# First full version of a fused layer (double LayerNorm, per-token linear attention over heads, MLP, top-2 dense MoE) in raw Bass, with register-counted semaphores and a software pipeline over 16 tiles

A Trainium2 kernel in raw Bass, reviewed for correctness before it was run.

## The reference

~~~python
import numpy as np
import jax
import jax.numpy as jnp
def _softmax(x, axis=-1):
    return jax.nn.softmax(x, axis=axis)
def _gelu(x):
    return jax.nn.gelu(x, approximate=True)
def _silu(x):
    return jax.nn.silu(x)
def _sigmoid(x):
    return jax.nn.sigmoid(x)
def _layernorm(x, axis=-1, eps=1e-05):
    m = jnp.mean(x, axis=axis, keepdims=True)
    v = jnp.var(x, axis=axis, keepdims=True)
    return (x - m) / jnp.sqrt(v + eps)
def _scatter_add(tgt, idx, src, axis=0):
    return tgt.at[idx].add(src)
def _segment_sum(src, seg, n):
    return jax.ops.segment_sum(src, seg, n)
kernel_name = 'mk_seq_preln_d1_jaxref_r4_b1bb38'
def setup_inputs(seed: int=0):
    np.random.seed(seed)
    _w = jnp.asarray
    def _L0_attn_setup():
        import jax, jax.numpy as jnp
        import numpy as np
        B, N, D, H = (4, 1024, 256, 16)
        HD = D // H
        MLP = 4 * D
        def _ln(x, w, b):
            m = x.mean(-1, keepdims=True)
            v = x.var(-1, keepdims=True)
            return (x - m) / jnp.sqrt(v + 1e-05) * w + b
        key = jax.random.key(seed)
        ks = jax.random.split(key, 12)
        s = 1.0 / np.sqrt(D)
        sm = 1.0 / np.sqrt(MLP)
        return {'q_x': jax.random.normal(ks[0], (B, N, D), jnp.float32), 'ln1_w': jnp.ones((D,), jnp.float32), 'ln1_b': jnp.zeros((D,), jnp.float32), 'wq': jax.random.normal(ks[1], (D, D), jnp.float32) * s, 'bq': jnp.zeros((D,), jnp.float32), 'wk': jax.random.normal(ks[2], (D, D), jnp.float32) * s, 'bk': jnp.zeros((D,), jnp.float32), 'wv': jax.random.normal(ks[3], (D, D), jnp.float32) * s, 'bv': jnp.zeros((D,), jnp.float32), 'wo': jax.random.normal(ks[4], (D, D), jnp.float32) * s, 'bo': jnp.zeros((D,), jnp.float32), 'ln2_w': jnp.ones((D,), jnp.float32), 'ln2_b': jnp.zeros((D,), jnp.float32), 'fc_w': jax.random.normal(ks[5], (D, MLP), jnp.float32) * s, 'fc_b': jnp.zeros((MLP,), jnp.float32), 'proj_w': jax.random.normal(ks[6], (MLP, D), jnp.float32) * sm, 'proj_b': jnp.zeros((D,), jnp.float32)}
    _L0_attn_in = _L0_attn_setup()
    def _L0_ffn_setup():
        import jax, jax.numpy as jnp
        import numpy as np
        NEG_INF = -1e+30
        K = 2
        key = jax.random.key(seed)
        ks = jax.random.split(key, 5)
        B, S, D, O, E = (8, 512, 256, 256, 8)
        scale = 1.0 / np.sqrt(D)
        return {'x': jax.random.normal(ks[0], (B, S, D), dtype=jnp.float32), 'gate_w': jax.random.normal(ks[1], (E, D), dtype=jnp.float32) * scale, 'gate_b': jnp.zeros((E,), dtype=jnp.float32), 'expert_w': jax.random.normal(ks[2], (E, O, D), dtype=jnp.float32) * scale, 'expert_b': jnp.zeros((E, O), dtype=jnp.float32)}
    _L0_ffn_in = _L0_ffn_setup()
    _d = {'L0_attn_q_x': _L0_attn_in['q_x'], 'L0_attn_ln1_w': _L0_attn_in['ln1_w'], 'L0_attn_ln1_b': _L0_attn_in['ln1_b'], 'L0_attn_wq': _L0_attn_in['wq'], 'L0_attn_bq': _L0_attn_in['bq'], 'L0_attn_wk': _L0_attn_in['wk'], 'L0_attn_bk': _L0_attn_in['bk'], 'L0_attn_wv': _L0_attn_in['wv'], 'L0_attn_bv': _L0_attn_in['bv'], 'L0_attn_wo': _L0_attn_in['wo'], 'L0_attn_bo': _L0_attn_in['bo'], 'L0_attn_ln2_w': _L0_attn_in['ln2_w'], 'L0_attn_ln2_b': _L0_attn_in['ln2_b'], 'L0_attn_fc_w': _L0_attn_in['fc_w'], 'L0_attn_fc_b': _L0_attn_in['fc_b'], 'L0_attn_proj_w': _L0_attn_in['proj_w'], 'L0_attn_proj_b': _L0_attn_in['proj_b'], 'L0_ffn_gate_w': _L0_ffn_in['gate_w'], 'L0_ffn_gate_b': _L0_ffn_in['gate_b'], 'L0_ffn_expert_w': _L0_ffn_in['expert_w'], 'L0_ffn_expert_b': _L0_ffn_in['expert_b']}
    _x0 = _d['L0_attn_q_x']
    _d['L0_attn_q_x'] = jax.random.normal(jax.random.fold_in(jax.random.key(seed), 1), (4, 2048, 256), dtype=_x0.dtype)
    del _x0
    return _d
def reference(L0_attn_q_x, L0_attn_ln1_w, L0_attn_ln1_b, L0_attn_wq, L0_attn_bq, L0_attn_wk, L0_attn_bk, L0_attn_wv, L0_attn_bv, L0_attn_wo, L0_attn_bo, L0_attn_ln2_w, L0_attn_ln2_b, L0_attn_fc_w, L0_attn_fc_b, L0_attn_proj_w, L0_attn_proj_b, L0_ffn_gate_w, L0_ffn_gate_b, L0_ffn_expert_w, L0_ffn_expert_b):
    def _L0_attn_ref(q_x, ln1_w, ln1_b, wq, bq, wk, bk, wv, bv, wo, bo, ln2_w, ln2_b, fc_w, fc_b, proj_w, proj_b):
        import jax, jax.numpy as jnp
        import numpy as np
        B, N, D, H = (4, 1024, 256, 16)
        HD = D // H
        MLP = 4 * D
        def _ln(x, w, b):
            m = x.mean(-1, keepdims=True)
            v = x.var(-1, keepdims=True)
            return (x - m) / jnp.sqrt(v + 1e-05) * w + b
        b, n, c = q_x.shape
        xn = _ln(q_x, ln1_w, ln1_b)
        q = (xn @ wq + bq).reshape(b, n, H, HD).transpose(0, 2, 1, 3)
        k = (xn @ wk + bk).reshape(b, n, H, HD).transpose(0, 2, 1, 3)
        v = (xn @ wv + bv).reshape(b, n, H, HD).transpose(0, 2, 1, 3)
        fq = jax.nn.elu(q) + 1.0
        fk = jax.nn.elu(k) + 1.0
        kv = jnp.einsum('bhnd,bhne->bnde', fk, v)
        qkv = jnp.einsum('bhnd,bnde->bhne', fq, kv)
        k_sum = fk.sum(axis=1)
        qk = jnp.einsum('bhnd,bnd->bhn', fq, k_sum)
        attn = qkv / (qk[..., None] + 1e-06)
        attn = attn.transpose(0, 2, 1, 3).reshape(b, n, c)
        attn = attn @ wo + bo
        x = q_x + attn
        h = _ln(x, ln2_w, ln2_b)
        h = jax.nn.gelu(h @ fc_w + fc_b, approximate=False)
        return x + (h @ proj_w + proj_b)
    def _L0_ffn_ref(x, gate_w, gate_b, expert_w, expert_b):
        import jax, jax.numpy as jnp
        import numpy as np
        NEG_INF = -1e+30
        K = 2
        pooled = x.mean(axis=1)
        logits = pooled @ gate_w.T + gate_b
        topk_vals, _ = jax.lax.top_k(logits, K)
        min_topk = topk_vals[:, -1:]
        masked = jnp.where(logits < min_topk, -jnp.inf, logits)
        gates = jax.nn.softmax(masked, axis=-1)
        expert_out = jax.nn.gelu(jnp.einsum('bsd,eod->beso', x, expert_w) + expert_b[None, :, None, :], approximate=False)
        return jnp.einsum('be,beso->bso', gates, expert_out)
    x = L0_attn_q_x
    x = x + _L0_attn_ref(_layernorm(x, axis=-1), L0_attn_ln1_w, L0_attn_ln1_b, L0_attn_wq, L0_attn_bq, L0_attn_wk, L0_attn_bk, L0_attn_wv, L0_attn_bv, L0_attn_wo, L0_attn_bo, L0_attn_ln2_w, L0_attn_ln2_b, L0_attn_fc_w, L0_attn_fc_b, L0_attn_proj_w, L0_attn_proj_b)
    x = x + _L0_ffn_ref(_layernorm(x, axis=-1), L0_ffn_gate_w, L0_ffn_gate_b, L0_ffn_expert_w, L0_ffn_expert_b)
    return x
_drawn_inputs = setup_inputs
def setup_inputs(seed=0):
    import zlib
    import numpy as np
    out = dict(_drawn_inputs(seed))
    spreads = {'L0_attn_ln1_w': (1.0, 0.2),
     'L0_attn_ln1_b': (0.0, 0.672),
     'L0_attn_bq': (0.0, 0.8),
     'L0_attn_bk': (0.0, 0.8),
     'L0_attn_bv': (0.0, 0.591),
     'L0_attn_bo': (0.0, 0.1),
     'L0_attn_ln2_w': (1.0, 0.2),
     'L0_attn_ln2_b': (0.0, 0.1),
     'L0_attn_fc_b': (0.0, 0.1),
     'L0_attn_proj_b': (0.0, 0.1),
     'L0_ffn_gate_b': (0.0, 0.1),
     'L0_ffn_expert_b': (0.0, 0.35)}
    factors = {'L0_attn_wq': 3.303}
    for name, (base, spread) in spreads.items():
        noise = np.random.default_rng([zlib.crc32(name.encode()), seed]).standard_normal(out[name].shape)
        drawn = base * np.exp(spread * noise) if base else spread * noise
        out[name] = jnp.asarray(drawn.astype(out[name].dtype))
    for name, factor in factors.items():
        out[name] = (out[name] * factor).astype(out[name].dtype)
    return out
~~~

## The kernel

A first version; none has passed the check yet.

The kernel computes the whole layer in fp32 over sixteen 512-token tiles. It is a software pipeline of stages (L, D1, D2, B, A1, A2, C, E, F, G) that every engine walks in the same order inside its own hardware loops. The semaphore targets taken from `at` come from one table, `INC`, so each such wait is a base count plus loop index times rate. Per-token attention over heads becomes masked 64x64 score blocks for groups of four tokens, with the head layout changed through DRAM scratch, and both LayerNorm affine terms are folded into the weights. Large buffers are shared (`qd`/`kd` in `hid`, `nd` in `ot`, `out_sb`/`acc`/`ge` in `feat`) so that everything stays in SBUF.

~~~python
import numpy as np
from contextlib import ExitStack
import concourse.bass as bass
from concourse import mybir
BATCH, SEQ, D = 4, 2048, 256
H, HD = 16, 16
MLP = 4 * D
E = 8
P = 128
NC = D // P
NM = MLP // P
T = 512
SUB = T // P
TILES = BATCH * SEQ // T
PER_BATCH = SEQ // T
RING = 4
NQ = 4
QT = T // NQ
TB = 4
GG = QT // TB
RG = 8
ROUNDS = GG // RG
EPS = 1e-5
DEN_EPS = 1e-6
LAG = {"L": 0, "D1": 0, "D2": 0, "B": 1, "A1": 2, "A2": 2, "C": 2, "E": 2, "F": 6}
FULL = ["L", "A1", "F", "A2", "B", "D1", "C", "D2", "E"]
INC = {
    "pt_full0": {"P": 1, "D2": 1, "B": 2, "C": 1, "E": 1, "F": 1, "G": 1},
    "pt_free0": {"P": 1, "D2": 1, "B": 2, "C": 1, "E": 1, "F": 1, "G": 1},
    "pt_full1": {"D2": 1, "B": 2, "C": 1, "E": 1, "F": 1},
    "pt_free1": {"D2": 1, "B": 2, "C": 1, "E": 1, "F": 1},
    "pq_full0": {"D2": 3, "B": 2, "A2": 1, "C": 5, "F": E},
    "pq_free0": {"D2": 3, "B": 2, "A2": 1, "C": 5, "F": E},
    "pq_full1": {"D2": 3, "B": 2, "A2": 1, "C": 5, "F": E},
    "pq_free1": {"D2": 3, "B": 2, "A2": 1, "C": 5, "F": E},
    "ps_full0": {"B": 4}, "ps_free0": {"B": 4},
    "ps_full1": {"B": 4}, "ps_free1": {"B": 4},
    "x_in": {"L": 16},
    "var_ready": {"D1": 1, "A2": 1, "C": 1},
    "rstd_ready": {"D1": 1, "A2": 1, "C": 1},
    "xhat_ready": {"D1": 1},
    "exp_ready": {"D2": 4},
    "feat_ready": {"D2": 4},
    "q_out": {"D2": 16}, "k_out": {"D2": 16}, "v_out": {"D2": 16},
    "q_in": {"D2": 64}, "k_in": {"D2": 64}, "v_in": {"D2": 128},
    "nd_out": {"B": 128}, "nd_in": {"B": 32},
    "attnT_ready": {"A1": 1},
    "y_ready": {"A2": 1}, "yb_ready": {"A2": 1}, "s_ready": {"A2": 1},
    "h_ready": {"A2": 1},
    "z_ready": {"C": 1},
    "pool_ready": {"G": 1}, "logit_ready": {"G": 1}, "gexp_ready": {"G": 1},
    "acc_ready": {"F": 2 * E},
    "out_stored": {"F": 16},
    "dve_chain": {"D1": 2, "A1": 2, "A2": 2, "C": 2, "G": 7},
    "pool_chain": {"A2": 1},
}
class Place:
    def __init__(self, stage, i, base, rates):
        self.stage, self.i, self.base, self.rates = stage, i, base, rates
        self.t = i - LAG[stage] if stage in LAG else None
    def at(self, name, more=0):
        value = self.base.get(name, 0) + more
        for index, rate in self.rates:
            if rate.get(name, 0):
                value = index * rate[name] + value
        return value
def total(stages):
    out = {}
    for name, by in INC.items():
        out[name] = sum(by.get(s, 0) for s in stages)
    return out
def plus(a, b, times=1):
    return {k: a.get(k, 0) + times * b.get(k, 0) for k in INC}
def walk(eng, run):
    base = total(["P"])
    def stages(names, i, rates):
        nonlocal base
        for s in names:
            run(Place(s, i, base, rates))
            base = plus(base, total([s]))
    def loop(lo, hi, names):
        nonlocal base
        rate = total(names)
        at = base
        with eng.Fori(0, hi - lo) as k:
            stages(names, k + lo, [(k, rate)])
        base = plus(at, rate, hi - lo)
    def drop(*out):
        return [s for s in FULL if s not in out]
    stages(["L", "D1", "D2"], 0, [])
    stages(["L", "B", "D1", "D2"], 1, [])
    loop(2, 6, drop("F"))
    at, rate, epoch = base, total(FULL), plus(total(["G"]), total(FULL), PER_BATCH)
    with eng.Fori(0, 2) as e:
        stages(["G"], 0, [(e, epoch)])
        with eng.Fori(0, PER_BATCH) as k:
            stages(FULL, e * PER_BATCH + k + 6, [(e, epoch), (k, rate)])
    base = plus(at, epoch, 2)
    stages(["G"], 0, [])
    loop(14, 16, FULL)
    stages(drop("L", "D1", "D2"), 16, [])
    stages(drop("L", "B", "D1", "D2"), 17, [])
    stages(["G"], 0, [])
    loop(18, 22, ["F"])
def build(nc, x, wqkv, wo, fcw, pjw, gw, ew, cols, rows, ident_d, mask_d, out):
    f32 = mybir.dt.float32
    ALU = mybir.AluOpType
    ACT = mybir.ActivationFunctionType
    AX = mybir.AxisListType.X
    ctx = ExitStack()
    with ctx:
        def sb(name, shape):
            return ctx.enter_context(nc.sbuf_tensor(name, shape, f32))
        def sem(name):
            return ctx.enter_context(nc.semaphore(name))
        w_qkv = sb("w_qkv", [P, 3, NC, D])
        w_o = sb("w_o", [P, NC, D])
        w_fc = sb("w_fc", [P, NC, MLP])
        w_pj = sb("w_pj", [P, NM, D])
        w_g = sb("w_g", [P, NC, E])
        w_e = sb("w_e", [P, E, NC, D])
        NCOL = 2 * 4 + 3 * NC + NM + E * NC
        col = sb("col", [P, NCOL])
        ln1w, ln1b, ln2w, ln2b = (col[:, NC * n:NC * (n + 1)] for n in range(4))
        b_qkv = col[:, 8:8 + 3 * NC]
        b_fc = col[:, 8 + 3 * NC:8 + 3 * NC + NM]
        b_e = col[:, 8 + 3 * NC + NM:NCOL]
        row = sb("row", [P, 2 * D + E])
        ident = sb("ident", [P, P])
        mask = sb("mask", [P, TB * H])
        mhalf = sb("mhalf", [P, 2 * SUB])
        x_sb = sb("x_sb", [P, RING, SUB, D])
        x2_sb = sb("x2_sb", [P, RING, SUB, D])
        zT = sb("zT", [P, RING, NC, T])
        pooled = sb("pooled", [P, NC, RING])
        mv1 = sb("mv1", [P, RING, SUB, 2])
        rs1 = sb("rs1", [P, RING, 2, SUB])
        stat = sb("stat", [P, SUB, 6])
        mv = sb("mv", [P, SUB, 2])
        var2 = sb("var2", [P, 2, SUB])
        rs = sb("rs", [P, SUB])
        xhat = sb("xhat", [P, SUB, D])
        hn = sb("hn", [P, SUB, D])
        z = sb("z", [P, SUB, D])
        xhT = sb("xhT", [P, NC, T])
        hT = sb("hT", [P, NC, T])
        expb = sb("expb", [P, 2, T])
        relub = sb("relub", [P, 2, T])
        feat = sb("feat", [P, 3, NC, T])
        out_sb = feat[:, 0].rearrange("p c t -> p (c t)").rearrange("p (s d) -> p s d", d=D)
        acc = feat[:, 1]
        ge = feat[:, 2]
        hid = sb("hid", [P, NM, T])
        qd = hid[:, 0:4].rearrange("p a b -> p (a b)").rearrange("p (h t) -> p h t", t=QT)
        kd = hid[:, 4:8].rearrange("p a b -> p (a b)").rearrange("p (h t) -> p h t", t=QT)
        vd = sb("vd", [P, 2, H, QT // 2])
        vb = sb("vb", [P, 2 * GG, 64])
        am = sb("am", [P, 2, 2, RG * 64])
        ot = sb("ot", [P, H, QT])
        nd = ot[:, :, :].rearrange("p h t -> p (h t)").rearrange("p (n c t) -> p n c t", n=2, c=NC)
        attnT = sb("attnT", [P, NC, T])
        x1 = sb("x1", [P, SUB, D])
        s_sb = sb("s_sb", [P, SUB, D])
        pb128 = sb("pb128", [P, NC, P])
        held_at = sb("held_at", [P, 1])
        g8 = sb("g8", [P, 6, E])
        gs = sb("gs", [P, 4])
        pt = [ctx.enter_context(nc.psum_tensor(f"pt{n}", [P, 512], f32)) for n in range(2)]
        pq = [ctx.enter_context(nc.psum_tensor(f"pq{n}", [P, 512], f32)) for n in range(2)]
        ps = [[ctx.enter_context(nc.psum_tensor(f"ps{n}{p}", [P, 512], f32)) for p in range(2)] for n in range(2)]
        qkv_dram = [nc.dram_tensor(f"scratch_{n}", (D, T), f32, kind="Internal").ap() for n in "qkv"]
        nd_dram = nc.dram_tensor("scratch_nd", (2, D, T), f32, kind="Internal").ap()
        S = {name: sem(name) for name in INC}
        w_in = [sem(f"w_in{n}") for n in range(10)]
        fold_done = sem("fold_done")
        const_done = sem("const_done")
        x_t = x.rearrange("(n s p) d -> n p s d", s=SUB, p=P)
        out_t = out.rearrange("(n s p) d -> n p s d", s=SUB, p=P)
        block = ctx.enter_context(nc.Block())
        held = sem("held")
        def waiter(eng, own=False):
            def wait(name, value):
                if not isinstance(value, int) or value > 0:
                    eng.wait_ge(S[name], value)
                    if own and not isinstance(value, int):
                        eng.sem_inc(held, 1)
            return wait
        @block.sync
        def _(sp):
            wait = waiter(sp, own=True)
            for n, (dst, src) in enumerate([
                (ident[:, :], ident_d), (col[:, :], cols), (w_qkv[:, :, :, :], wqkv), (row[:, :], rows),
                (mask[:, :], mask_d), (w_fc[:, :, :], fcw), (w_o[:, :, :], wo), (w_pj[:, :, :], pjw),
                (w_g[:, :, :], gw), (w_e[:, :, :, :], ew),
            ]):
                sp.dma_start(dst, src).then_inc(w_in[n], 16)
            def run(p):
                at = p.at
                if p.stage == "L":
                    wait("xhat_ready", at("xhat_ready"))
                    sp.dma_start(x_sb[:, p.t % RING], x_t[p.t]).then_inc(S["x_in"], 16)
                if p.stage == "D2":
                    for n, c in enumerate("qkv"):
                        wait(f"{c}_in", at(f"{c}_in"))
                        if n < 2:
                            wait("feat_ready", at("feat_ready", 2 * n + 2))
                        else:
                            for b in range(2):
                                wait(f"pq_free{b}", at(f"pq_free{b}", 3))
                        sp.dma_start(qkv_dram[n].rearrange("(c p) t -> p c t", p=P),
                                     feat[:, n]).then_inc(S[f"{c}_out"], 16)
                    wait("pq_full1", at("pq_full1"))
                    for n, (c, dst) in enumerate((("q", qd), ("k", kd))):
                        wait(f"{c}_out", at(f"{c}_out", 16))
                        src = qkv_dram[n].rearrange("(h d) t -> d h t", d=HD)
                        for q in range(NQ):
                            sp.dma_start(dst[32 * q:32 * q + HD], src[:, :, QT * q:QT * (q + 1)]).then_inc(S[f"{c}_in"], 16)
                    wait("v_out", at("v_out", 16))
                    if isinstance(p.t, int) and p.t == 0:
                        sp.wait_ge(const_done, 5)
                    for j in range(NQ):
                        src = qkv_dram[2].rearrange("(h d) (p b j t) -> p j b d h t", d=HD, p=2, b=2, j=2)
                        for b in range(2):
                            sp.dma_start(vd[32 * j:32 * j + HD, b], src[j // 2, j % 2, b]).then_inc(S["v_in"], 16)
                if p.stage == "B":
                    for b in range(2):
                        wait(f"pq_free{b}", at(f"pq_free{b}", ROUNDS // 2))
                    for q in range(NQ):
                        for n in range(2):
                            sp.dma_start(nd_dram[n].rearrange("(h e) t -> e h t", e=HD)[:, :, QT * q:QT * (q + 1)],
                                         ot[32 * q + HD * n:32 * q + HD * (n + 1)]).then_inc(S["nd_out"], 16)
                    wait("nd_out", at("nd_out", 128))
                    for n in range(2):
                        sp.dma_start(nd[:, n], nd_dram[n].rearrange("(c p) t -> p c t", p=P)).then_inc(S["nd_in"], 16)
                if p.stage == "F":
                    for u in range(2):
                        wait(f"pt_free{u}", at(f"pt_free{u}", 1))
                    sp.dma_start(out_t[p.t], out_sb).then_inc(S["out_stored"], 16)
            walk(sp, run)
            sp.wait_ge(S["out_stored"], 16 * TILES)
        @block.gpsimd
        def _(pool):
            wait = waiter(pool)
            nc.gpsimd.memset(mhalf[:, :], -0.5).then_inc(const_done, 1)
            nc.gpsimd.memset(vd[:, :, :, :], 0.0).then_inc(const_done, 1)
            nc.gpsimd.memset(vb[:, :, :], 0.0).then_inc(const_done, 1)
            pool.wait_ge(const_done, 3)
            nc.gpsimd.memset(vb[0:64, :, HD:2 * HD], 1.0).then_inc(const_done, 1)
            nc.gpsimd.memset(vb[64:128, :, 32 + HD:32 + 2 * HD], 1.0).then_inc(const_done, 1)
            pool.wait_ge(const_done, 5)
            pool.wait_ge(w_in[3], 16)
            def rows_of(lo):
                return row[:, lo:lo + D].unsqueeze(1).broadcast_to([P, SUB, D])
            def run(p):
                at = p.at
                if p.stage == "D1":
                    wait("var_ready", at("var_ready", 1))
                    nc.gpsimd.tensor_tensor(rs1[:, p.t % RING], var2[:, :, :],
                                            mhalf[:, :].rearrange("p (a s) -> p a s", a=2), ALU.pow).then_inc(S["rstd_ready"], 1)
                if p.stage == "A2":
                    wait("xhat_ready", at("xhat_ready"))
                    nc.gpsimd.tensor_tensor(s_sb[:, :, :], x_sb[:, p.t % RING], rows_of(D), ALU.add).then_inc(S["pool_chain"], 1)
                    wait("y_ready", at("y_ready", 1))
                    nc.gpsimd.tensor_tensor(x1[:, :, :], x1[:, :, :], rows_of(0), ALU.add).then_inc(S["yb_ready"], 1)
                    wait("var_ready", at("var_ready", 1))
                    nc.gpsimd.tensor_tensor(rs[:, :], var2[:, 0], mhalf[:, 0:SUB], ALU.pow).then_inc(S["rstd_ready"], 1)
                    for u in range(2):
                        wait(f"pq_free{u}", at(f"pq_free{u}", 1))
                    wait("pool_chain", at("pool_chain", 1))
                    nc.gpsimd.tensor_tensor(s_sb[:, :, :], s_sb[:, :, :], x1[:, :, :], ALU.add).then_inc(S["s_ready"], 1)
                if p.stage == "C":
                    wait("var_ready", at("var_ready", 1))
                    nc.gpsimd.tensor_tensor(rs[:, :], var2[:, 0], mhalf[:, 0:SUB], ALU.pow).then_inc(S["rstd_ready"], 1)
            walk(pool, run)
        @block.scalar
        def _(act):
            wait = waiter(act)
            act.wait_ge(fold_done, 1)
            def run(p):
                at = p.at
                if p.stage == "D2":
                    for c in range(NC):
                        wait(f"pt_full{c}", at(f"pt_full{c}", 1))
                        nc.scalar.activation(xhT[:, c], pt[c][:, :], ACT.Identity).then_inc(S[f"pt_free{c}"], 1)
                    wait("acc_ready", at("acc_ready"))
                    for j in range(3 * NC):
                        wait(f"pq_full{j % 2}", at(f"pq_full{j % 2}", j // 2 + 1))
                        if j < 2 * NC:
                            wait("feat_ready", at("feat_ready", max(j - 1, 0)))
                            nc.scalar.activation(expb[:, j % 2], pq[j % 2][:, :], ACT.Exp,
                                                 bias=b_qkv[:, j:j + 1]).then_inc(S["exp_ready"], 1)
                        else:
                            if j == 2 * NC:
                                wait("v_out", at("v_out"))
                            dst = feat[:, 2, j % 2].rearrange("p (q j t g) -> p j q t g", q=NQ, j=2, t=TB)
                            src = pq[j % 2][:, :].rearrange("p (q t j g) -> p j q t g", q=NQ, j=2, t=TB)
                            for half in range(2):
                                last = nc.scalar.activation(dst[:, half], src[:, half], ACT.Identity,
                                                            bias=b_qkv[:, j:j + 1])
                            last.then_inc(S[f"pq_free{j % 2}"], 1)
                if p.stage == "B":
                    if isinstance(p.t, int) and p.t == 0:
                        act.wait_ge(const_done, 5)
                    for u in range(4):
                        wait(f"pt_full{u % 2}", at(f"pt_full{u % 2}", u // 2 + 1))
                        src = pt[u % 2][:, :].rearrange("p (g j e) -> p j g e", g=4, j=NQ)
                        dst = vb[:, :, :].rearrange("p (j g) e -> p j g e", j=NQ)[:, :, 4 * u:4 * u + 4]
                        for b in range(2):
                            last = nc.scalar.activation(dst[64 * b:64 * b + 64, :, :, 32 * b:32 * b + HD],
                                                        src[64 * b:64 * b + 64, :, :, 0:HD], ACT.Identity)
                        last.then_inc(S[f"pt_free{u % 2}"], 1)
                    wait("attnT_ready", at("attnT_ready"))
                    for r in range(ROUNDS):
                        wait(f"pq_full{r % 2}", at(f"pq_full{r % 2}", r // 2 + 1))
                        dst = ot[:, :, :].rearrange("p h (t g) -> p g h t", t=TB)[:, RG * r:RG * (r + 1)]
                        src = pq[r % 2][:, :].rearrange("p (g h t) -> p g h t", g=RG, h=H)
                        nc.scalar.activation(dst, src, ACT.Identity).then_inc(S[f"pq_free{r % 2}"], 1)
                if p.stage == "C":
                    for c in range(NC):
                        wait(f"pt_full{c}", at(f"pt_full{c}", 1))
                        nc.scalar.activation(hT[:, c], pt[c][:, :], ACT.Identity).then_inc(S[f"pt_free{c}"], 1)
                    for m in range(NM):
                        wait(f"pq_full{m % 2}", at(f"pq_full{m % 2}", m // 2 + 1))
                        nc.scalar.activation(hid[:, m], pq[m % 2][:, :], ACT.Gelu,
                                             bias=b_fc[:, m:m + 1]).then_inc(S[f"pq_free{m % 2}"], 1)
                if p.stage == "E":
                    for c in range(NC):
                        wait(f"pt_full{c}", at(f"pt_full{c}", 1))
                        nc.scalar.activation(zT[:, p.t % RING, c], pt[c][:, :], ACT.Identity,
                                             accum_out=pooled[:, c, bass.ds(p.t % RING, 1)]).then_inc(S[f"pt_free{c}"], 1)
                if p.stage == "G":
                    wait("logit_ready", at("logit_ready", 1))
                    nc.scalar.activation(g8[:, 3], g8[:, 2], ACT.Exp).then_inc(S["gexp_ready"], 1)
                if p.stage == "F":
                    wait("v_out", at("v_out"))
                    for j in range(2 * E):
                        wait(f"pq_full{j % 2}", at(f"pq_full{j % 2}", j // 2 + 1))
                        wait("acc_ready", at("acc_ready", max(j - 1, 0)))
                        nc.scalar.activation(ge[:, j % 2], pq[j % 2][:, :], ACT.Gelu,
                                             bias=b_e[:, j:j + 1]).then_inc(S[f"pq_free{j % 2}"], 1)
            walk(act, run)
        @block.vector
        def _(dve):
            wait = waiter(dve)
            dve.wait_ge(w_in[1], 16)
            dve.wait_ge(S["pt_full0"], 1)
            nc.vector.tensor_tensor(col[:, 8:8 + 3 * NC + NM], col[:, 8:8 + 3 * NC + NM],
                                    pt[0][:, 0:3 * NC + NM], ALU.add).then_inc(S["pt_free0"], 1)
            for n in range(3):
                for c in range(NC):
                    nc.vector.tensor_scalar(w_qkv[:, n, c], w_qkv[:, n, c], ln1w[:, c:c + 1], None, ALU.mult)
            for c in range(NC):
                last = nc.vector.tensor_scalar(w_fc[:, c], w_fc[:, c], ln2w[:, c:c + 1], None, ALU.mult)
            last.then_inc(fold_done, 1)
            dve.wait_ge(w_in[3], 16)
            dve.wait_ge(w_in[4], 16)
            dve.wait_ge(const_done, 5)
            def run(p):
                at = p.at
                links = [0]
                def link(ins):
                    links[0] += 1
                    ins.then_inc(S["dve_chain"], 1)
                    wait("dve_chain", at("dve_chain", links[0]))
                def transposed():
                    wait("pt_free0", at("pt_free0"))
                    wait("pt_free1", at("pt_free1"))
                def hold():
                    nc.vector.memset(held_at[:, :], 0.0)
                def stats(src, into):
                    hold()
                    for s in range(SUB):
                        last = nc.vector.bn_stats(stat[:, s], src[:, s])
                    link(last)
                    hold()
                    for s in range(SUB):
                        last = nc.vector.bn_aggr(into[:, s], stat[:, s])
                    link(last)
                def normed(dst, src, mean, rstd):
                    for s in range(SUB):
                        last = nc.vector.tensor_scalar(dst[:, s], src[:, s], mean(s), rstd(s), ALU.subtract, ALU.mult)
                    return last
                if p.stage in ("D1", "A2"):
                    slot = p.t % RING
                    m1 = mv1[:, slot]
                    r1 = rs1[:, slot]
                if p.stage == "D1":
                    wait("x_in", at("x_in"))
                    stats(x_sb[:, slot], mv)
                    nc.vector.tensor_copy(m1, mv[:, :, :])
                    nc.vector.tensor_scalar(var2[:, 0], mv[:, :, 1], 1.0 + EPS, EPS * EPS, ALU.mult, ALU.add)
                    nc.vector.tensor_scalar(var2[:, 1], mv[:, :, 1], EPS, None, ALU.add).then_inc(S["var_ready"], 1)
                    wait("rstd_ready", at("rstd_ready", 1))
                    transposed()
                    normed(xhat, x_sb[:, slot], lambda s: m1[:, s, 0:1], lambda s: r1[:, 0, s:s + 1]).then_inc(S["xhat_ready"], 1)
                if p.stage == "D2":
                    wait("out_stored", at("out_stored"))
                    for j in range(2 * NC):
                        if j % NC == 0:
                            c = "qk"[j // NC]
                            wait(f"{c}_out", at(f"{c}_out"))
                        wait("exp_ready", at("exp_ready", j + 1))
                        nc.vector.tensor_scalar(relub[:, j % 2], pq[j % 2][:, :], b_qkv[:, j:j + 1], 0.0,
                                                ALU.add, ALU.max).then_inc(S[f"pq_free{j % 2}"], 1)
                        wait(f"pq_free{j % 2}", at(f"pq_free{j % 2}", j // 2 + 1))
                        nc.vector.scalar_tensor_tensor(feat[:, j // NC, j % NC], expb[:, j % 2], 1.0, relub[:, j % 2],
                                                       ALU.min, ALU.add).then_inc(S["feat_ready"], 1)
                if p.stage == "B":
                    for r in range(ROUNDS):
                        if r >= 2:
                            wait(f"pq_full{r % 2}", at(f"pq_full{r % 2}", (r - 2) // 2 + 1))
                        for h in range(2):
                            wait(f"ps_full{r % 2}", at(f"ps_full{r % 2}", 2 * (r // 2) + h + 1))
                            nc.vector.tensor_tensor(am[:, r % 2, h].rearrange("p (g n) -> p g n", g=RG),
                                                    ps[r % 2][h][:, :].rearrange("p (g n) -> p g n", g=RG),
                                                    mask[:, :].unsqueeze(1).broadcast_to([P, RG, TB * H]),
                                                    ALU.mult).then_inc(S[f"ps_free{r % 2}"], 1)
                if p.stage == "A1":
                    wait("nd_in", at("nd_in"))
                    link(nc.vector.tensor_scalar(nd[:, 1], nd[:, 1], DEN_EPS, None, ALU.add))
                    link(nc.vector.reciprocal(nd[:, 1], nd[:, 1]))
                    nc.vector.tensor_tensor(attnT[:, :, :], nd[:, 0], nd[:, 1], ALU.mult).then_inc(S["attnT_ready"], 1)
                if p.stage == "A2":
                    wait("s_ready", at("s_ready"))
                    normed(x1, x_sb[:, slot], lambda s: m1[:, s, 0:1], lambda s: r1[:, 1, s:s + 1]).then_inc(S["y_ready"], 1)
                    wait("yb_ready", at("yb_ready", 1))
                    for u in range(2):
                        wait(f"pq_full{u}", at(f"pq_full{u}", 1))
                        o = x1[:, 2 * u:2 * u + 2].rearrange("p s d -> p (s d)")
                        nc.vector.tensor_tensor(o, o, pq[u][:, :], ALU.add).then_inc(S[f"pq_free{u}"], 1)
                    wait("pq_free1", at("pq_free1", 1))
                    stats(x1, mv)
                    nc.vector.tensor_scalar(var2[:, 0], mv[:, :, 1], EPS, None, ALU.add).then_inc(S["var_ready"], 1)
                    wait("rstd_ready", at("rstd_ready", 1))
                    transposed()
                    normed(hn, x1, lambda s: mv[:, s, 0:1], lambda s: rs[:, s:s + 1]).then_inc(S["h_ready"], 1)
                if p.stage == "C":
                    wait("s_ready", at("s_ready"))
                    x2 = x2_sb[:, p.t % RING]
                    for u in range(2):
                        wait(f"pq_full{u}", at(f"pq_full{u}", 5))
                        nc.vector.tensor_tensor(x2[:, 2 * u:2 * u + 2], pq[u][:, :].rearrange("p (s d) -> p s d", d=D),
                                                s_sb[:, 2 * u:2 * u + 2], ALU.add).then_inc(S[f"pq_free{u}"], 1)
                    wait("pq_free1", at("pq_free1", 5))
                    stats(x2, mv)
                    nc.vector.tensor_scalar(var2[:, 0], mv[:, :, 1], EPS, None, ALU.add).then_inc(S["var_ready"], 1)
                    wait("rstd_ready", at("rstd_ready", 1))
                    transposed()
                    normed(z, x2, lambda s: mv[:, s, 0:1], lambda s: rs[:, s:s + 1]).then_inc(S["z_ready"], 1)
                if p.stage == "G":
                    transposed()
                    link(nc.vector.reduce_sum(gs[:, 0:NC], pooled[:, :, :], AX))
                    for c in range(NC):
                        last = nc.vector.tensor_copy(pb128[:, c], gs[:, c:c + 1].broadcast_to([P, P]))
                    last.then_inc(S["pool_ready"], 1)
                    wait("pt_full0", at("pt_full0", 1))
                    link(nc.vector.scalar_tensor_tensor(g8[:, 0], pt[0][:, 0:E], 1.0 / SEQ, row[:, 2 * D:2 * D + E],
                                                        ALU.mult, ALU.add))
                    hold()
                    link(nc.vector.max(g8[:, 1], g8[:, 0]))
                    nc.vector.tensor_scalar(g8[:, 2], g8[:, 0], g8[:, 1, 0:1], None, ALU.subtract).then_inc(S["logit_ready"], 1)
                    link(nc.vector.tensor_scalar(g8[:, 4], g8[:, 0], g8[:, 1, 1:2], None, ALU.is_ge))
                    wait("gexp_ready", at("gexp_ready", 1))
                    link(nc.vector.tensor_tensor(g8[:, 3], g8[:, 3], g8[:, 4], ALU.mult))
                    link(nc.vector.reduce_sum(gs[:, 2:3], g8[:, 3], AX))
                    link(nc.vector.reciprocal(gs[:, 3:4], gs[:, 2:3]))
                    nc.vector.tensor_scalar(g8[:, 5], g8[:, 3], gs[:, 3:4], None, ALU.mult).then_inc(S["pt_free0"], 1)
                if p.stage == "F":
                    wait("pt_free0", at("pt_free0"))
                    wait("k_out", at("k_out"))
                    for j in range(2 * E):
                        e, m = j // 2, j % 2
                        wait(f"pq_free{m}", at(f"pq_free{m}", e + 1))
                        if e == 0:
                            ins = nc.vector.tensor_scalar(acc[:, m], ge[:, m], g8[:, 5, 0:1], None, ALU.mult)
                        else:
                            wait("acc_ready", at("acc_ready", j - 1))
                            ins = nc.vector.scalar_tensor_tensor(acc[:, m], ge[:, m], g8[:, 5, e:e + 1], acc[:, m],
                                                                 ALU.mult, ALU.add)
                        ins.then_inc(S["acc_ready"], 1)
                    wait("q_out", at("q_out"))
                    wait("out_stored", at("out_stored"))
                    for u in range(2):
                        wait(f"pt_full{u}", at(f"pt_full{u}", 1))
                        nc.vector.tensor_tensor(out_sb[:, 2 * u:2 * u + 2], pt[u][:, :].rearrange("p (s d) -> p s d", d=D),
                                                x2_sb[:, p.t % RING, 2 * u:2 * u + 2], ALU.add).then_inc(S[f"pt_free{u}"], 1)
            walk(dve, run)
        @block.tensor
        def _(pe):
            wait = waiter(pe)
            for n in (0, 1, 2, 5):
                pe.wait_ge(w_in[n], 16)
            for n in range(3 * NC + NM):
                for c in range(NC):
                    if n < 3 * NC:
                        w, b = w_qkv[:, n // NC, c, P * (n % NC):P * (n % NC + 1)], ln1b[:, c:c + 1]
                    else:
                        w, b = w_fc[:, c, P * (n - 3 * NC):P * (n - 3 * NC + 1)], ln2b[:, c:c + 1]
                    last = nc.tensor.matmul(pt[0][:, n:n + 1], w, b, start=(c == 0), stop=(c == NC - 1))
            last.then_inc(S["pt_full0"], 1)
            pe.wait_ge(fold_done, 1)
            for n in range(6, 10):
                pe.wait_ge(w_in[n], 16)
            def run(p):
                at = p.at
                def bank_q(n, k):
                    wait(f"pq_free{n}", at(f"pq_free{n}", k))
                def transposes(src):
                    for c in range(NC):
                        wait(f"pt_free{c}", at(f"pt_free{c}"))
                        for s in range(SUB):
                            last = nc.tensor.transpose(pt[c][:, P * s:P * (s + 1)], src[:, s, P * c:P * (c + 1)], ident[:, :])
                        last.then_inc(S[f"pt_full{c}"], 1)
                def copied(k):
                    for c in range(2):
                        wait(f"pt_free{c}", at(f"pt_free{c}", k))
                if p.stage == "D2":
                    wait("xhat_ready", at("xhat_ready"))
                    transposes(xhat)
                    copied(1)
                    for j in range(3 * NC):
                        bank_q(j % 2, j // 2)
                        for c in range(NC):
                            last = nc.tensor.matmul(pq[j % 2][:, :], w_qkv[:, j // NC, c, P * (j % NC):P * (j % NC + 1)],
                                                    xhT[:, c], start=(c == 0), stop=(c == NC - 1))
                        last.then_inc(S[f"pq_full{j % 2}"], 1)
                if p.stage == "B":
                    wait("v_in", at("v_in"))
                    for u in range(4):
                        wait(f"pt_free{u % 2}", at(f"pt_free{u % 2}", u // 2))
                        for g in range(4):
                            last = nc.tensor.transpose(pt[u % 2][:, P * g:P * (g + 1)],
                                                       vd[:, :, :, :].rearrange("p b h t -> p (b h t)")[:, 4 * u + g::GG // 2], ident[:, :])
                        last.then_inc(S[f"pt_full{u % 2}"], 1)
                    wait("q_in", at("q_in"))
                    wait("k_in", at("k_in"))
                    def weighted(r):
                        wait(f"ps_free{r % 2}", at(f"ps_free{r % 2}", 2 * (r // 2) + 2))
                        bank_q(r % 2, r // 2)
                        for g in range(RG):
                            for h in range(2):
                                last = nc.tensor.matmul(pq[r % 2][64 * h:64 * h + 64, 64 * g:64 * g + 64],
                                                        vb[:, GG * h + RG * r + g], am[:, r % 2, h, 64 * g:64 * g + 64],
                                                        start=True, stop=True)
                        last.then_inc(S[f"pq_full{r % 2}"], 1)
                    def block_of(src, q, gg):
                        return src[q:q + HD].rearrange("d h t -> d (h t)")[:, gg::GG]
                    for r in range(ROUNDS):
                        wait(f"ps_free{r % 2}", at(f"ps_free{r % 2}", 2 * (r // 2)))
                        for h in range(2):
                            for g in range(RG):
                                gg = RG * r + g
                                for b in range(2):
                                    q = 32 * (2 * h + b)
                                    last = nc.tensor.matmul(ps[r % 2][h][64 * b:64 * b + 64, 64 * g:64 * g + 64],
                                                            block_of(kd, q, gg), block_of(qd, q, gg),
                                                            start=True, stop=True)
                            last.then_inc(S[f"ps_full{r % 2}"], 1)
                        if r == 1:
                            copied(2)
                        if r >= 1:
                            weighted(r - 1)
                    weighted(ROUNDS - 1)
                if p.stage == "A2":
                    wait("attnT_ready", at("attnT_ready"))
                    for u in range(2):
                        bank_q(u, 0)
                        for s in range(2):
                            for c in range(NC):
                                lo = P * (2 * u + s)
                                last = nc.tensor.matmul(pq[u][:, D * s:D * (s + 1)], attnT[:, c, lo:lo + P], w_o[:, c],
                                                        start=(c == 0), stop=(c == NC - 1))
                        last.then_inc(S[f"pq_full{u}"], 1)
                if p.stage == "C":
                    wait("h_ready", at("h_ready"))
                    transposes(hn)
                    copied(1)
                    for m in range(NM):
                        bank_q(m % 2, m // 2)
                        for c in range(NC):
                            last = nc.tensor.matmul(pq[m % 2][:, :], w_fc[:, c, P * m:P * (m + 1)], hT[:, c],
                                                    start=(c == 0), stop=(c == NC - 1))
                        last.then_inc(S[f"pq_full{m % 2}"], 1)
                    bank_q(0, NM // 2)
                    bank_q(1, NM // 2)
                    for u in range(2):
                        bank_q(u, 4)
                        for s in range(2):
                            for m in range(NM):
                                lo = P * (2 * u + s)
                                last = nc.tensor.matmul(pq[u][:, D * s:D * (s + 1)], hid[:, m, lo:lo + P], w_pj[:, m],
                                                        start=(m == 0), stop=(m == NM - 1))
                        last.then_inc(S[f"pq_full{u}"], 1)
                if p.stage == "E":
                    wait("z_ready", at("z_ready"))
                    transposes(z)
                if p.stage == "G":
                    wait("pool_ready", at("pool_ready", 1))
                    wait("pt_free0", at("pt_free0"))
                    for c in range(NC):
                        last = nc.tensor.matmul(pt[0][:, 0:E], pb128[:, c], w_g[:, c], start=(c == 0), stop=(c == NC - 1))
                    last.then_inc(S["pt_full0"], 1)
                if p.stage == "F":
                    copied(0)
                    for j in range(2 * E):
                        e, m = j // 2, j % 2
                        bank_q(m, e)
                        for c in range(NC):
                            last = nc.tensor.matmul(pq[m][:, :], w_e[:, e, c, P * m:P * (m + 1)], zT[:, p.t % RING, c],
                                                    start=(c == 0), stop=(c == NC - 1))
                        last.then_inc(S[f"pq_full{m}"], 1)
                    wait("acc_ready", at("acc_ready", 2 * E))
                    for u in range(2):
                        wait(f"pt_free{u}", at(f"pt_free{u}"))
                        for s in range(2):
                            for m in range(NC):
                                lo = P * (2 * u + s)
                                last = nc.tensor.transpose(pt[u][:, D * s + P * m:D * s + P * (m + 1)],
                                                           acc[:, m, lo:lo + P], ident[:, :])
                        last.then_inc(S[f"pt_full{u}"], 1)
            walk(pe, run)
def kernel(**inputs):
    import concourse.bacc as bacc
    from concourse.bass_utils import run_bass_kernel_spmd
    get = {k.replace("L0_", ""): np.asarray(v) for k, v in inputs.items()}
    def chunks(w):
        return np.moveaxis(w.reshape(-1, P, *w.shape[1:]), 1, 0)
    arrays = {
        "x": get["attn_q_x"].reshape(BATCH * SEQ, D),
        "wqkv": np.stack([chunks(get["attn_w" + n]) for n in "qkv"], 1),
        "wo": chunks(get["attn_wo"]),
        "fcw": chunks(get["attn_fc_w"]),
        "pjw": chunks(get["attn_proj_w"]),
        "gw": chunks(get["ffn_gate_w"].T),
        "ew": np.stack([chunks(w.T) for w in get["ffn_expert_w"]], 1),
        "cols": np.concatenate([chunks(get[n]) for n in (
            "attn_ln1_w", "attn_ln1_b", "attn_ln2_w", "attn_ln2_b", "attn_bq", "attn_bk", "attn_bv", "attn_fc_b")]
            + [chunks(b) for b in get["ffn_expert_b"]], 1),
        "rows": np.tile(np.concatenate([get["attn_bo"], get["attn_proj_b"], get["ffn_gate_b"]])[None], (P, 1)),
        "ident": np.eye(P, dtype=np.float32),
        "mask": (np.arange(P)[:, None] % TB == np.arange(TB * H)[None] % TB).astype(np.float32),
    }
    nc = bacc.Bacc("TRN2", target_bir_lowering=False, num_devices=1)
    maps, args = {}, []
    for name, a in arrays.items():
        a = np.ascontiguousarray(a)
        maps[f"in_{name}"] = a
        args.append(nc.dram_tensor(f"in_{name}", a.shape, mybir.dt.from_np(a.dtype), kind="ExternalInput").ap())
    out = nc.dram_tensor("out", (BATCH * SEQ, D), mybir.dt.float32, kind="ExternalOutput").ap()
    build(nc, *args, out)
    r = run_bass_kernel_spmd(nc, [maps], core_ids=[0])
    return r.results[0]["out"].reshape(BATCH, SEQ, D)
~~~

## The check

The check is the build for the chip, then a run in the instruction-level simulator with its race detector on. The run must end, and the outputs must be finite and agree with the reference within bounds. The ways it can end:

A. it passes
B. a data race: two accesses to the same memory (SBUF, PSUM or DRAM) that nothing orders, a PSUM bank conflict among them
C. a semaphore race: a wait that different increments can meet, or an increment or clear that is not ordered with a wait and can change what the wait sees
D. deadlock or hang: instructions wait on each other for ever, whether the build finds the cycle, the simulator stops, or the run times out
E. NaN or inf turns up in an output or on the way
F. wrong values: finite, but they differ from the reference by more than the check allows
G. a read of memory that was never written or still holds another tile's data, or an access out of bounds
H. the build refuses the kernel: no space, an operand or instruction that the hardware rules do not allow, or a check of the builder such as low-precision accumulation
I. the chip stops the program with an error

## The review, before the run

**Space.** The SBUF tensors sum to about 51,400 floats, or 205.5 KB per partition. That is under the roughly 208 KiB usable per the Trainium skill's SBUF page. PSUM holds `pt` 2, `pq` 2 and `ps` 4, exactly eight banks.

**Counts against `INC`.**
- `dve_chain`: two links each in D1, A1, A2 and C, and seven in G. These match.
- `pq_*`: D2 3, B 2, A2 1, C 4+1, F 8 per bank. These match.
- `pt_*`: B 2, and one each for D2, C, E and F; G uses only `pt0`. These match.
- DMA: `q_in` 4x16=64, `v_in` 8x16=128, `nd_out` 8x16=128, `nd_in` 32. Every wait asks for a whole set, so no partial DMA count can satisfy it.
- `epoch` is G plus four FULL, and `base` is rebuilt after each loop. The largest count is 2048.

**Aliased buffers.**
- `hid`/`qd`/`kd`: the gathers wait for `pq_full1` at base, which is the end of PE's stage C (of B at i=1). ACT's Gelu waits for a C matmul that follows all of B on PE.
- `ot`/`nd`: SP waits for `nd_out` +128 before overwriting. ACT waits for `attnT_ready` before the next `ot` write. `nd_dram` reuse is ordered through the same chain.
- `feat`: F waits for `q_out`, `k_out` and `v_out`. D2 waits for `out_stored` on DVE and `acc_ready` on ACT.

**Rings.** F at i reads slot (i-6)%4, the slot C and E refill at i, and F comes first on DVE and PE. L(i) waits for D1(i-1); on DVE and Pool that follows A2(i-2), the last reader of the slot. `s_sb` has no direct wait against C's read, but Pool has already waited for C's `var_ready`, which DVE signals after that read.

**PSUM.** In D2, DVE touches a bank only after `exp_ready`, so ACT and DVE never read one bank together. The PSUM page says different row tiles must not write one bank and quadrant together. Scores go to `ps[r % 2][h][64*b:...]` from row tile `32*(2*h+b)`, so each bank and quadrant has one row tile. Each `start=True` group finishes before the next begins in its bank.

**Same-engine hazards.** `relub`, `acc`, `stat`, `mv`, `g8` and `gs` all have a wait between DVE writer and reader. Pool waits on `pool_chain` before its second `s_sb` add. Each `hold()` is followed by a linked wait.

**Deadlock.** Waits name only earlier stages or earlier steps of the same stage. In B, PE issues scores 0 and 1, then `weighted(0)`, matching DVE and ACT.

**Layout.** Column n of a block is (h, t4), with token gg+32*t4 in quarter 2h+b, and the mask compares n%4. The v path writes columns (q, j, t4, g), gathers to partition block 2p+j, transposes with step 16, and lands in `vb` at 32p+16j+g. `weighted` reads `GG*h + RG*r + g`, which agrees. Unused `vd` partitions are zeroed before the full-height transposes.

**Maths.** The double LayerNorm is (x-m)/sqrt(v(1+eps)+eps²), as coded. `min(exp,1)+max(q,0)` equals elu+1. Bias folds finish on PE before the weights are scaled. G's second maximum gives the top-2 threshold. fp32 throughout leaves margin.

**Least trust.** Correctness of data and order closes; builder acceptance does not. Two places stand out. The score matmuls have K=16 at start partition 96 with a 64-column output. The TensorE page lists row positions 0/32/64/96, which supports them. The second is the `tensor_scalar` in `normed`, which takes `x_sb`, `m1` and `r1` all at register offsets, two of them as pointer scalars. Pool `pow` and the register-valued waits in front of `reciprocal` and `reduce_sum` are smaller unknowns. The `hold()` memsets and the `held` increments on SP show that such limits were considered.

A 58%, B 8%, C 4%, D 5%, E 1%, F 6%, G 3%, H 14%, I 1%

Forecast: A.

## The result

The version passed the check.

## Why

The pass covers the build, a finished run, the race detector and the values. No earlier try and no run with a part left out is shown, so the reasons below come from the code. Each slip is marked "not run".

**Counts in the loops.** One table, `INC`, feeds every target taken from `at` through `value = index * rate[name] + value`, and every engine walks the same list. For `pq_full1`, one trip of `FULL` adds F 8, A2 1, B 2, C 5 and D2 3, which is 19. The walk gives 16 trips each of L and F and four of G, so the last wait, `16 * TILES`, is reachable. One wrong entry would shift every later target of that semaphore by that amount per trip, giving a wait that never ends or one met too early (not run).

**`hid` holding `qd` and `kd`.** In a `FULL` trip, the base at D2 for `pq_full1` is the trip's start plus 16, which is C's last projection bank. So `wait("pq_full1", at("pq_full1"))` holds the gathers until PE has read all of `hid`. The next Gelu into `hid` waits for a C matmul, and PE issues that after B has read `qd` and `kd`. With D2 placed before C in `FULL`, C's Gelu would write to the memory of the new q and k before B reads them (not run).

**`ot` holding `nd`.** SP gathers into `nd` only after `wait("nd_out", at("nd_out", 128))`, the whole set of eight stores. ACT's `wait("attnT_ready", at("attnT_ready"))` keeps the next B's copies out until A1 has consumed `nd`. PE's A2 waits for the same count before B's `weighted` matmuls, and ACT's copies wait for those through `pq_full`, so the order is also held by a second path.

**`feat` holding `out_sb`, `acc` and `ge`.** F waits for `q_out`, `k_out` and `v_out` on the engine that writes each part. D2 waits for `out_stored` on DVE and `acc_ready` on ACT. PE's transposes of `acc` precede its D2 matmuls, and DVE's D2 writes wait for `exp_ready`, which depends on those matmuls.

**Banks with two readers.** In D2, ACT's Exp and DVE both read the q and k results in `pq`. DVE waits for `exp_ready` first, and for these results only DVE's instruction raises `pq_free`. Releasing the bank from the Exp would let PE overwrite what DVE still has to read (not run). Scores go to `ps[r % 2][h][64 * b:64 * b + 64, ...]` from partition `32 * (2 * h + b)`, so each bank and quadrant has one row tile. Putting both `h` in one bank would put two row tiles in the same quadrants (not run).

**PSUM written-bits.** Every matmul group opens with `start`, and its second and later matmuls follow at once on PE, so no group is cut by another in its bank.

**Dependences inside DVE.** `link` makes DVE wait on its own increment. D2 does the same with `pq_free` between writing and reading `relub`. F does it with `acc_ready` at `j - 1`, which covers the write to `acc[:, m]` two steps earlier.

**Layout.** Token `32*t + 16*j + g` of a quarter is stored at `64*j + 16*t + g`. The step-16 transposes then give rows (b, h, t). Block `16*j + g` within each half of `vb` is the `gg` used by `block_of`, so scores and values meet on the same four tokens.

**Space.** The tiles take about 205,500 bytes per partition, some 7,500 under 208 KiB. Separate memory for `qd` and `kd` would need 16,384 more.

**Not settled.** Nothing shows whether the `hold()` memsets and SP's `sem_inc(held, 1)` are needed. No value margin is printed.

## On a chip

Nothing shown is a chip run, so the speed of the pipeline, the on-chip accuracy of `Exp`, `Gelu` and `ALU.pow`, and the behaviour of the register-valued waits there are all open. The matmul groups do at least not rely on PSUM's earlier contents, since each opens with `start`; the flags that `nc.tensor.transpose` sets are not shown.

## The review in hindsight

The forecast was right. The deciding step was following each shared buffer to a concrete wait, above all reading `pq_full1` at base as "the end of PE's stage C" and `nd_out` +128 as the whole set of stores. Matching `INC` against the emitted increments, and following the v path to `GG*h + RG*r + g`, closed the counts and the layout.

The least trusted places, score matmuls at start partition 96 and the `tensor_scalar` in `normed` with three operands at register offsets, were both accepted by the build. Treating them as open was fair, because no line of the kernel could settle them.

Two arguments are thinner than their conclusions. The deadlock paragraph rests on one general sentence and the order in B. It does not follow SP, which handles the loads, both layout changes and the final stores in one queue. The walk order L, F, B, D2 on SP would have shown that each of its waits is fed by work the other engines can reach without SP's later DMAs. The remark on `hold()` says a linked wait follows, but leaves open what the memset is for.

## What to carry to other kernels

When several engines share one table of semaphore increments across loops, work out one target with real numbers and name the instruction that supplies the last increment; here 16 within a trip is C's last projection bank.
For a buffer that holds two things in turn, find a wait in both directions, and check that the stage order in the loop makes that wait mean the last reader.
For a PSUM bank with two readers, let the second reader wait for the first and let only the second release the bank.
